# A change to a kernel

A Trainium2 kernel in raw Bass. Each change is traced through the code before it is run; then its result is given, and at the end why.

## The inputs

The reference program's inputs, by name, type and shape:

~~~text
x: float32 [4, 256, 256]
itok_BxS_13_99985: int32 [4, 256]
ctx_2048: float32 [4, 256, 256]
L0_attn_Wq: float32 [256, 256]
L0_attn_Wk: float32 [256, 256]
L0_attn_Wv: float32 [256, 256]
L0_attn_Wo: float32 [256, 256]
L0_attn_Wg1: float32 [256, 16]
L0_attn_Wg2: float32 [16, 256]
L0_attn_norm_weight: float32 [256]
L0_ffn_conv_w: float32 [256, 2]
L0_ffn_Wq: float32 [256, 128]
L0_ffn_Wk: float32 [256, 128]
L0_ffn_Wv: float32 [256, 256]
L0_ffn_Wg: float32 [256, 256]
L0_ffn_router_w: float32 [16, 16, 2]
L0_ffn_Wout: float32 [256, 256]
~~~

## The kernel

This version passes the check below. Parts that the changes do not touch are left out, as marked.

~~~python
from contextlib import ExitStack
import numpy as np
import concourse.bass as bass
from concourse import mybir
ALU = mybir.AluOpType
ACT = mybir.ActivationFunctionType
AX = mybir.AxisListType
F32 = mybir.dt.float32
I32 = mybir.dt.int32
P = 128
B, S, D = 4, 256, 256
TILES = B * S // P
KT = D // P
H, HD = 16, 16
HK = 8
L = B
E = 4
VOCAB = 12500
PER_EXPERT = VOCAB // E
LN_EPS, RMS_EPS = 1e-5, 1e-6
C_IDENT = 0
C_CAUSAL = C_IDENT + P
C_ROPE = C_CAUSAL + P
# ... lines 24 to 30 stand in the diff
C_END = C_SLOT + P
SLOTS = 7
ITEMS = [(0, 2), (2, 4), (4, 6), (6, 7)]
GROUPS = [(0, 0, 2), (0, 2, 4), (1, 0, 2), (1, 2, 3), (1, 3, 4)]
LATE = len(GROUPS) - 2
def shape_constants():
    c = np.zeros((P, C_END), np.float32)
    p = np.arange(P)
# ... lines 39 to 47 stand in the diff
        ang = (positions.astype(np.float32)[:, None] * theta[None, :]).astype(np.float64)
        cos, sin = np.cos(ang), np.sin(ang)
        return np.stack([np.concatenate([cos, cos], -1), np.concatenate([-sin, sin], -1)], 1)
    for half in range(2):
        c[:, C_ROPE + half * 2 * HD:C_ROPE + (half + 1) * 2 * HD] = rope(p + P * half, HD).reshape(P, -1)
    c[:, C_DECAY:C_DECAY + H] = np.exp(-slope[None, :] * (p[:, None] - 64.0))
    c[:, C_DECAY + H:C_DECAY + 2 * H] = np.exp(-slope[None, :] * (64.0 - p[:, None]))
    for n in range(4):
        c[:, C_HEAD + n] = p // HD % 4 == n
    c[:, C_ROPE2:C_ROPE2 + L * 2 * HK] = rope(-np.arange(L), HK).reshape(1, -1)
    c[:, C_TRIL:C_TRIL + L * L * H] = np.repeat(np.tril(np.ones((L, L))).reshape(-1), H)[None]
# ... lines 59 to 61 left out
def decoder_block(nc, x, tokens, ctx, wq, wk, wv, wo, wg1, wg2, norm_w, conv_w, fwq, fwk, fwv, fwg, router, fwout,
                  consts, out):
    stack = ExitStack()
    with stack:
        def sb(name, shape, dt=F32):
            return stack.enter_context(nc.sbuf_tensor(name, shape, dt))
        bank = [stack.enter_context(nc.psum_tensor(f"bank{i}", [P, 512], F32)) for i in range(8)]
        made = {}
        def S_(name):
            if name not in made:
                made[name] = stack.enter_context(nc.semaphore(name))
            return made[name]
        con = sb("con", [P, C_END])
        x_sb = sb("x_sb", [P, TILES, D])
# ... lines 76 to 84 stand in the diff
        ctxT = sb("ctxT", [P, E, KT, D])
        slot_w = sb("slot_w", [P, SLOTS, KT, D])
        ones = sb("ones", [P, P])
        tok_c = sb("tok_c", [P, B, 2], I32)
        tok_f = sb("tok_f", [P, B, 2])
        ge = sb("ge", [P, B, 2, E - 1])
        onehot = sb("onehot", [P, B, 2, E])
        ranks = sb("ranks", [P, B, 2, E])
        over = sb("over", [P, 2, E, 4])
        tiles_of = sb("tiles_of", [P, 2, E])
        first = sb("first", [P, 2, E])
        pos_f = sb("pos_f", [P, B, 2])
        pos = sb("pos", [P, B, 2], I32)
        before = sb("before", [P, 2, E - 1, SLOTS])
        slot_f = sb("slot_f", [P, 2, SLOTS])
        slot_e = sb("slot_e", [P, 2, SLOTS], I32)
# ... lines 101 to 106 left out
        gate = sb("gate", [P, TILES, D])
        qk = sb("qk", [P, 2, 2 * D])
        rcos = sb("rcos", [P, 2, 2 * D])
        rsin = sb("rsin", [P, 2, 2 * D])
# ... lines 111 to 116 stand in the diff
        oT = sb("oT", [P, 2, 512])
        og = sb("og", [P, 4, D])
        osq = sb("osq", [P, 2, D])
# ... lines 120 to 125 left out
        agg = sb("agg", [P, 3, TILES, 2])
        rstd = sb("rstd", [P, 3, TILES])
        shift = sb("shift", [P, 3, TILES])
        newton = sb("newton", [P, 3, L * H])
        h1 = sb("h1", [P, TILES, D])
        xs = sb("xs", [P, SLOTS, D])
# ... lines 132 to 134 left out
        ys = qkr
        yg = sb("yg", [P, L, D])
# ... lines 137 to 143 stand in the diff
        ys_d = [nc.dram_tensor(f"ys_d{c}", (SLOTS * P, D), F32) for c in range(2)]
        x2 = sb("x2", [P, 2, D])
        h2 = h1
        prev = qk[:, 1, :].rearrange("p (c k n) -> p c k n", c=2, k=KT)
        after = qx[:, :, :, :, :].rearrange("p b k h n -> p (b k h n)")
# ... lines 149 to 153 left out
        keys = [xT[:, :, :].rearrange("p k n -> p (k n)"), rope_tab[:, :, :, :].rearrange("p f a n -> p (f a n)")]
        fo = w_qk[:, :, :].rearrange("p k n -> p (k n)")
        fg = gate
# ... lines 157 to 178 left out
        ident = con[:, C_IDENT:C_IDENT + P]
        causal = con[:, C_CAUSAL:C_CAUSAL + P]
        rope_c = con[:, C_ROPE:C_ROPE + 4 * HD].rearrange("p (f c d) -> p f c d", f=2, c=2)
        decay = con[:, C_DECAY:C_DECAY + 2 * H].rearrange("p (c h) -> p c h", c=2)
        rope2 = con[:, C_ROPE2:C_ROPE2 + L * 2 * HK].rearrange("p (l c d) -> p l c d", l=L, c=2)
# ... lines 184 to 189 stand in the diff
            return ap.rearrange("p (h e) -> p h e", e=e)
        def two(ap):
            return ap.rearrange("p (k n) -> p k n", k=KT)
# ... lines 193 to 206 left out
        def _(eng):
            eng.dma_start(con[:, :], consts).then_inc(S_("consts_in"), 16)
            for g in range(TILES // 2):
                if g == 1:
                    eng.dma_start(w_v[:, :, :], rows(wv)).then_inc(S_("wv_in"), 16)
# ... lines 212 to 214 left out
            eng.dma_start(w_o[:, :, :], rows(wo)).then_inc(S_("wo_in"), 16)
            eng.dma_start(ctx_sb[:, :, :, :], ctx.rearrange("e (k p) d -> p e k d", p=P)).then_inc(S_("ctx_in"), 16)
            eng.dma_start(f_w1[:, :, 0:128], rows(fwq)).then_inc(S_("f_in"), 16)
            eng.dma_start(f_w1[:, :, 384:512], rows(fwk)).then_inc(S_("f_in"), 16)
            eng.dma_start(f_w1[:, :, 128:384], rows(fwv)).then_inc(S_("f_in"), 16)
            eng.dma_start(f_w2[:, :, 0:D], rows(fwg)).then_inc(S_("f_in"), 16)
            eng.dma_start(f_out[:, :, :], rows(fwout)).then_inc(S_("f_in"), 16)
            eng.dma_start(cw[:, :, :], rows(conv_w)).then_inc(S_("f_in"), 16)
            eng.dma_start(rt[:, :, :, :].rearrange("p h e r -> p (h e r)"),
                          router.rearrange("h e r -> (h e r)").partition_broadcast(P)).then_inc(S_("f_in"), 16)
# ... lines 225 to 267 stand in the diff
                    for qk_ in range(2):
                        eng.tensor_tensor(
                            heads(rope_tab[:, half, cs, qk_ * D:(qk_ + 1) * D]),
                            rope_c[:, half, cs, :].unsqueeze(1).to_broadcast([P, H, HD]),
                            decay[:, qk_, :].unsqueeze(2).to_broadcast([P, H, HD]),
                            ALU.mult).then_inc(S_("rope_tab"), 1)
            def sine_part(i):
# ... lines 275 to 278 left out
                src = qk[:, i % 2, :].rearrange("p (h s d) -> p h s d", s=2, d=HD // 2)
                dst = rsin[:, i % 2, :].rearrange("p (h s d) -> p h s d", s=2, d=HD // 2)
                tab = rope_tab[:, i // L, 1, :].rearrange("p (h s d) -> p h s d", s=2, d=HD // 2)
                for s in range(2):
                    eng.tensor_tensor(dst[:, :, s, :], src[:, :, 1 - s, :], tab[:, :, s, :], ALU.mult)\
                       .then_inc(S_("sine"), 1)
            def scale_o(i):
# ... lines 286 to 288 left out
                eng.tensor_tensor(heads(on[:, i % 2, :]), heads(og[:, i % 4, :]),
                                  ors[:, i // 2 % 2, i % 2, :].unsqueeze(2).to_broadcast([P, H, HD]), ALU.mult)\
# ... lines 291 to 320 left out
            def ln_scale(n, i):
                ln_rstd(n, i)
                eng.wait_ge(S_(f"ln{n}_rstd"), 2 * i + 2)
                eng.tensor_scalar(shift[:, n, i:i + 1], agg[:, n, i, 0:1], rstd[:, n, i:i + 1], -1.0,
                                  ALU.mult, ALU.mult).then_inc(S_(f"ln{n}_shift"), 1)
            def scatter(j):
# ... lines 327 to 331 left out
                eng.indirect_dma_start(xs_d[c][:, :], bass.IndirectOffsetOnAxis(ap=pos[:, l, c:c + 1], axis=0),
                                       h1[:, j, :], None).then_inc(S_(f"scattered{c}"), 16)
# ... lines 334 to 353 left out
            def route_weights(g):
# ... lines 355 to 377 left out
                eng.tensor_tensor(sm, sm, tril[:, l0:l1, 0:l1, :], ALU.mult).then_inc(S_("same"), 1)
# ... lines 379 to 489 left out
            root_of_last(2)
            root_of_last(3)
# ... lines 492 to 501 stand in the diff
               .then_inc(S_("tok_in"), 16)
            def silu_qk(i):
# ... lines 504 to 507 left out
            def copy_v(i):
# ... lines 509 to 514 left out
                eng.activation(v_sb[:, i % 3, :, 0:HD], heads(bank[1][:, 0:D]), ACT.Copy).then_inc(S_("v_copied"), 1)
            def expand_q(i):
                eng.wait_ge(S_("qkT_made"), i + 1)
                if i >= 2:
                    eng.wait_ge(S_("scores_made"), 4 * (i - 1))
                    eng.wait_ge(S_("o_made"), 4 * (i - 1))
# ... lines 521 to 526 stand in the diff
                    eng.wait_ge(S_("scores_made"), 4 * (i - 1))
                eng.activation(kT[:, i % 2, :, :], two(bank[7][:, 0:D]), ACT.Copy).then_inc(S_("kT_copied"), 1)
# ... lines 529 to 541 left out
            def copy_ctxT(n):
                eng.wait_ge(S_("ctxT_made"), n + 1)
                eng.activation(ctxT[:, n, :, :], bank[3 + n % 2][:, :].rearrange("p (k d) -> p k d", k=KT), ACT.Copy)\
                   .then_inc(S_("ctxT_copied"), 1)
            def copy_oT(i):
# ... lines 547 to 549 left out
                eng.activation(oT[:, i % 2, :], bank[5][:, :], ACT.Copy).then_inc(S_("oT_copied"), 1)
            def copy_onT(i):
                eng.wait_ge(S_("onT_made"), i + 1)
# ... lines 553 to 561 stand in the diff
                if i == 0:
                    for n in range(E):
                        copy_ctxT(n)
                if i + 1 < TILES:
                    silu_qk(i + 1)
                if i + 1 < TILES:
# ... lines 568 to 576 left out
            def copy_xsT(n):
                s0, s1 = ITEMS[n % len(ITEMS)]
                eng.wait_ge(S_("xsT_made"), n + 1)
                if n >= 2:
                    eng.wait_ge(S_("z_made"), n - 1)
                eng.activation(xsT[:, n % 2, :, 0:s1 - s0, :],
                               bank[7][:, :].rearrange("p (k s n) -> p k s n", k=KT, s=2)[:, :, 0:s1 - s0, :], ACT.Copy)\
                   .then_inc(S_("xsT_copied"), 1)
            def silu_z(n):
                s0, s1 = ITEMS[n % len(ITEMS)]
# ... lines 587 to 589 left out
                eng.activation(zsil[:, n % 2, 0:(s1 - s0) * D], bank[0][:, 0:(s1 - s0) * D], ACT.Silu)\
                   .then_inc(S_("z_silu"), 1)
            def copy_ys(n):
                s0, s1 = ITEMS[n % len(ITEMS)]
                eng.wait_ge(S_("y_made"), n + 1)
                if n >= 2:
                    eng.wait_ge(S_(f"ys_stored{(n - 2) % len(ITEMS)}"), 16 * ((n - 2) // len(ITEMS) + 1))
# ... lines 597 to 599 left out
                eng.dma_start(ys_d[n // len(ITEMS)][s0 * P:s1 * P, :].rearrange("(s q) d -> q s d", q=P),
                              ys[:, n % 2, 0:(s1 - s0) * D].rearrange("p (s d) -> p s d", d=D))\
                   .then_inc(S_(f"ys_stored{n % len(ITEMS)}"), 16)
# ... lines 603 to 612 left out
            def copy_step(j):
                l, c = j % L, j // L
                eng.wait_ge(S_("f2_made"), j + 1)
                eng.activation(fd[:, c, l, :], bank[5][:, D:D + H], ACT.Copy).then_inc(S_("d_copied"), 1)
# ... lines 617 to 625 left out
                eng.activation(fv[:, c, l, :], bank[6][:, P:3 * P], ACT.Copy).then_inc(S_("fv_copied"), 1)
                if l < 2:
                    eng.wait_ge(S_("f3_made"), 2 * c + l + 1)
                    eng.activation(keys[c][:, (4 * l + 2) * P:(4 * l + 4 - l) * P], bank[2 * (1 - c)][:, 0:(2 - l) * P],
                                   ACT.Copy)\
# ... lines 631 to 641 left out
            def copy_fT(g):
# ... lines 643 to 647 left out
                eng.activation(fT[:, 0:n, :, :].rearrange("p l k n -> p (l k n)"), bank[1][:, 0:n * D], ACT.Copy)\
                   .then_inc(S_("fT_copied"), 1)
            def step_in(j):
                silu_conv(j)
                if j % L < L - 1:
# ... lines 653 to 673 stand in the diff
            copy_ctxT(0)
            copy_ctxT(1)
# ... lines 676 to 798 left out
            finish(5)
            finish(6)
# ... lines 801 to 815 stand in the diff
                ins.then_inc(S_("dve_chain"), 1)
                eng.wait_ge(S_("dve_chain"), chain[0])
            def mark_experts():
                eng.wait_ge(S_("tok_in"), 16)
                link(eng.tensor_copy(tok_f[:, :, :], tok_c[:, :, :]))
                for e in range(1, E):
                    link(eng.tensor_scalar(ge[:, :, :, e - 1], tok_f[:, :, :], float(e * PER_EXPERT), None, ALU.is_ge))
                eng.tensor_scalar(onehot[:, :, :, 0], ge[:, :, :, 0], -1.0, 1.0, ALU.mult, ALU.add)\
                   .then_inc(S_("onehot"), 1)
                eng.tensor_tensor(onehot[:, :, :, 1:E - 1], ge[:, :, :, 0:E - 2], ge[:, :, :, 1:E - 1], ALU.subtract)\
                   .then_inc(S_("onehot"), 1)
                eng.tensor_copy(onehot[:, :, :, E - 1], ge[:, :, :, E - 2]).then_inc(S_("onehot"), 1)
            def place_tokens():
                eng.wait_ge(S_("ranked"), 1)
                rank = bank[6][:, 0:TILES * E].rearrange("p (b c e) -> p b c e", b=B, c=2)
                total = bank[6][:, TILES * E:TILES * E + 2 * E].rearrange("p (c e) -> p c e", c=2)
# ... lines 832 to 835 left out
                link(eng.tensor_scalar(first[:, :, 0:1], tiles_of[:, :, 0:1], 0.0, None, ALU.mult))
                for e in range(1, E):
                    link(eng.tensor_tensor(first[:, :, e:e + 1], first[:, :, e - 1:e], tiles_of[:, :, e - 1:e], ALU.add))
                link(eng.scalar_tensor_tensor(out=ranks[:, :, :, :],
                                              in0=first[:, :, :].unsqueeze(1).to_broadcast([P, B, 2, E]),
                                              scalar=float(P), in1=rank, op0=ALU.mult, op1=ALU.add))
                link(eng.tensor_tensor(ranks[:, :, :, :], ranks[:, :, :, :], onehot[:, :, :, :], ALU.mult))
# ... lines 843 to 848 left out
                eng.tensor_copy(slot_e[:, :, :], slot_f[:, :, :]).then_inc(S_("slots_known"), 1)
            def inverse_root(dst, src, n, scale, eps, done):
                v, a = newton[:, 0, 0:n], newton[:, 1, 0:n]
                link(eng.tensor_scalar(v, src, scale, eps, ALU.mult, ALU.add))
                link(eng.tensor_scalar(dst.bitcast(I32), v.bitcast(I32), -0.5, float(0x5f3759df), ALU.mult, ALU.add))
                for step in range(3):
                    link(eng.scalar_tensor_tensor(out=a, in0=v, scalar=-0.5, in1=dst, op0=ALU.mult, op1=ALU.mult))
                    link(eng.tensor_tensor(a, a, dst, ALU.mult))
                    last = eng.scalar_tensor_tensor(out=dst, in0=a, scalar=1.5, in1=dst, op0=ALU.add, op1=ALU.mult)
                    if step < 2:
                        link(last)
                last.then_inc(S_(done), 1)
            def rope_cos(i):
                eng.wait_ge(S_("qk_silu"), i + 1)
                eng.wait_ge(S_("rope_tab"), 4 * (i // L + 1))
                eng.tensor_tensor(rcos[:, i % 2, :], qk[:, i % 2, :], rope_tab[:, i // L, 0, :], ALU.mult)\
                   .then_inc(S_("cosine"), 1)
            def rope_add(i):
# ... lines 867 to 872 left out
                eng.tensor_tensor(qkr[:, i % 2, :], rcos[:, i % 2, :], rsin[:, i % 2, :], ALU.add)\
                   .then_inc(S_("roped"), 1)
            def mask_scores(i, g):
# ... lines 876 to 878 left out
                eng.tensor_tensor(probs[:, i % 2, 4 * g:4 * g + 4, :],
                                  bank[3 + g % 2][:, :].rearrange("p (h n) -> p h n", h=4),
# ... lines 881 to 896 stand in the diff
                eng.wait_ge(S_("o_squared"), i + 1)
                if i >= 4 and i % 2 == 0:
                    eng.wait_ge(S_("o_rstd"), i // 2 - 1)
                eng.tensor_reduce(oms[:, i // 2 % 2, i % 2, :], heads(osq[:, i % 2, :]), AX.X, ALU.add)\
                   .then_inc(S_("o_ms"), 1)
            def root_o(n):
# ... lines 903 to 905 left out
                inverse_root(ors[:, n % 2, :, :].rearrange("p i h -> p (i h)"),
                             oms[:, n % 2, :, :].rearrange("p i h -> p (i h)"), 2 * H, 1.0 / HD, RMS_EPS, "o_rstd")
# ... lines 908 to 927 left out
            def centre_values(k):
                eng.wait_ge(S_("wd"), KT)
                link(eng.tensor_reduce(wv_sum[:, k, :], heads(f_w1[:, k, 128:384]), AX.X, ALU.add))
                eng.scalar_tensor_tensor(out=heads(f_w1[:, k, 128:384]),
                                         in0=wv_sum[:, k, :].unsqueeze(2).to_broadcast([P, H, HD]),
                                         scalar=-1.0 / HD, in1=heads(f_w1[:, k, 128:384]),
                                         op0=ALU.mult, op1=ALU.add).then_inc(S_("wv_centred"), 1)
# ... lines 935 to 958 left out
            def activate(n):
                s0, s1 = ITEMS[n % len(ITEMS)]
# ... lines 961 to 964 left out
                eng.tensor_tensor(aT[:, n % 2, 0:s1 - s0, :, :].rearrange("p s f n -> p (s f n)"), zsil[:, n % 2, 0:m],
                                  bank[0][:, 0:m], ALU.mult).then_inc(S_("activated"), 1)
# ... lines 967 to 973 left out
            def conv_step(j):
# ... lines 975 to 978 left out
                for k in range(KT):
# ... lines 980 to 982 left out
                    else:
                        eng.wait_ge(S_("prev"), prev_of(j - 1) + k + 1)
                        eng.scalar_tensor_tensor(out=conv[:, j % 2, k, :], in0=bank[h2_bank(j)][:, k * P:(k + 1) * P],
                                                 scalar=cw[:, k, 1:2], in1=prev[:, (j - 1) % 2, k, :],
                                                 op0=ALU.mult, op1=ALU.add).then_inc(S_("conv"), 1)
# ... lines 988 to 1002 left out
            def pair_weights(g):
# ... lines 1004 to 1013 left out
                eng.tensor_tensor(wg, sm, coef[:, 0:n * H].rearrange("p (l h) -> p l h", l=n).unsqueeze(2)
                                  .to_broadcast([P, n, l1, H]), ALU.mult).then_inc(S_("weights"), 1)
            def weigh_pairs(g):
# ... lines 1017 to 1021 left out
                for l in range(l0, l1):
                    a, b = pair(l), pair(l + 1)
                    eng.tensor_tensor(amat[:, a * H:b * H].rearrange("p (m h) -> p m h", h=H),
                                      dots[:, a * H:b * H].rearrange("p (m h) -> p m h", h=H),
                                      wg[:, l - l0, 0:l + 1, :], ALU.mult).then_inc(S_("amat"), 1)
# ... lines 1027 to 1057 left out
            def head_var(g):
                c, l0, l1 = GROUPS[g]
                eng.wait_ge(S_("f_sq"), g + 1)
                eng.tensor_reduce(fvar[:, l0 * H:l1 * H], heads(fsq[:, l0 * D:l1 * D]), AX.X, ALU.add)\
                   .then_inc(S_("f_var"), 1)
            def head_rstd(g0, g1):
                c, l0, l1 = GROUPS[g0][0], GROUPS[g0][1], GROUPS[g1][2]
                s = slice(l0 * H, l1 * H)
# ... lines 1066 to 1068 left out
                inverse_root(frs[:, s], fvar[:, s], (l1 - l0) * H, 1.0 / HD, LN_EPS, "f_rstd")
            def residual3(g):
                c, l0, l1 = GROUPS[g]
                eng.wait_ge(S_("fout_made"), L * c + l1)
                for l in range(l0, l1):
                    j = L * c + l
                    if j >= 4:
                        eng.wait_ge(S_("out_done"), j - 3)
                    eng.tensor_tensor(x3[:, j % 4, :], bank[4][:, (l - l0) * D:(l - l0 + 1) * D], h2[:, j, :],
# ... lines 1078 to 1087 stand in the diff
            copy_xT(4)
            copy_xT(5)
            rope_cos(0)
# ... lines 1091 to 1239 left out
        def _(eng):
            def transpose2(dst, src):
                for k in range(KT):
                    last = eng.transpose(dst[:, k * P:(k + 1) * P], src[:, k * P:(k + 1) * P], ident)
                return last
            def project(dst, lhsT, w):
# ... lines 1246 to 1257 stand in the diff
                eng.wait_ge(S_(f"x_in{t // 2}"), 16)
# ... lines 1259 to 1271 stand in the diff
                else:
                    eng.wait_ge(S_("qk_silu"), i)
                eng.wait_ge(S_("xT_copied"), max(i, 1) + 1)
                project(bank[0][:, :], xT[:, :, i * P:(i + 1) * P], w_qk[:, :, :]).then_inc(S_("qk_made"), 1)
            def proj_v(i):
# ... lines 1277 to 1279 left out
                    eng.wait_ge(S_("v_copied"), i)
                if i >= 3:
# ... lines 1282 to 1306 stand in the diff
            def scores(i, f):
                eng.wait_ge(S_("q_expanded"), 4 * i + 4)
                eng.wait_ge(S_("kT_copied"), i + 1)
                for half in range(2):
                    done = 4 * i + 2 * f + half
                    if done >= 2:
# ... lines 1313 to 1318 stand in the diff
                               start=True, stop=True).then_inc(S_("scores_made"), 1)
            def attend(i, g):
                if g == 0:
# ... lines 1322 to 1338 stand in the diff
                                      probs[:, i % 2, h, :], start=(i < L), stop=True)
                last.then_inc(S_("o_made"), 1)
            def make_state(i):
# ... lines 1342 to 1349 stand in the diff
                eng.wait_ge(S_("oT_copied"), i + 1)
                eng.wait_ge(S_("v_copied"), min(i + 3, TILES))
                if i:
                    eng.wait_ge(S_("gated"), i)
                for g in range(4):
                    last = eng.transpose(bank[1][:, g * P:(g + 1) * P], oT[:, i % 2, g * P:(g + 1) * P], ident)
                last.then_inc(S_("o_back"), 1)
# ... lines 1357 to 1364 stand in the diff
                    for r in range(KT):
                        last = eng.transpose(bank[3 + n % 2][:, k * D + r * P:k * D + (r + 1) * P],
                                             ctx_sb[:, n, r, k * P:(k + 1) * P], ident)
                last.then_inc(S_("ctxT_made"), 1)
            def rank_tokens():
                flat = onehot[:, :, :, :].rearrange("p b c e -> p (b c e)")
                n, m = TILES * E, 2 * E
                eng.wait_ge(S_("ones"), 1)
                eng.wait_ge(S_("onehot"), 3)
                eng.wait_ge(S_("xT_copied"), TILES)
# ... lines 1375 to 1377 left out
                for b in range(B):
                    last = eng.matmul(bank[6][:, n:n + m], ones[:, :], flat[:, b * m:(b + 1) * m],
                                      start=(b == 0), stop=(b == B - 1))
                last.then_inc(S_("ranked"), 1)
            def attention_round(i):
                turn_q(i)
                turn_k(i)
                if i == 0:
                    for n in range(E):
# ... lines 1387 to 1411 left out
            def project_o(i):
# ... lines 1413 to 1415 left out
                project(bank[6][:, D:2 * D], onT[:, i % 2, :, :], w_o[:, :, :]).then_inc(S_("wo_made"), 1)
            def turn_slots(n):
                c, m = n // len(ITEMS), n % len(ITEMS)
                s0, s1 = ITEMS[m]
                eng.wait_ge(S_(f"xs_in{m}"), 16 * (c + 1))
                if n:
                    eng.wait_ge(S_("xsT_copied"), n)
                else:
                    eng.wait_ge(S_("kT_copied"), TILES)
                for q in range(s0, s1):
                    for k in range(KT):
                        a = (2 * k + q - s0) * P
                        last = eng.transpose(bank[7][:, a:a + P], xs[:, q, k * P:(k + 1) * P], ident)
                last.then_inc(S_("xsT_made"), 1)
            def slots_up(n):
                c, m = n // len(ITEMS), n % len(ITEMS)
                s0, s1 = ITEMS[m]
# ... lines 1433 to 1435 left out
                else:
                    eng.wait_ge(S_("qk_silu"), TILES)
                for q in range(s0, s1):
                    eng.wait_ge(S_(f"slot_w{q}"), 16 * (c + 1))
                    for f in range(KT):
                        a = (2 * (q - s0) + f) * P
                        for k in range(KT):
                            last = eng.matmul(bank[0][:, a:a + P], slot_w[:, q, k, f * P:(f + 1) * P],
                                              xsT[:, n % 2, k, q - s0, :], start=(k == 0), stop=(k == KT - 1))
                last.then_inc(S_("z_made"), 1)
            def slots_down(n):
                m = n % len(ITEMS)
                s0, s1 = ITEMS[m]
# ... lines 1449 to 1451 left out
                else:
                    eng.wait_ge(S_("probs"), 4 * TILES)
                for q in range(s0, s1):
                    for f in range(KT):
                        last = eng.matmul(bank[3][:, (q - s0) * D:(q - s0 + 1) * D], aT[:, n % 2, q - s0, f, :],
                                          slot_w[:, q, f, :], start=(f == 0), stop=(f == KT - 1))
                last.then_inc(S_("y_made"), 1)
            def transpose_h2(j):
                eng.wait_ge(S_("h2_done"), j + 1)
                if j == 0:
                    eng.wait_ge(S_("q_expanded"), 4 * TILES)
# ... lines 1463 to 1466 left out
                else:
                    eng.wait_ge(S_("conv"), 2 * (j - 1))
                    eng.wait_ge(S_("prev"), prev_of(j - 1))
                    if j == L + 1:
                        eng.wait_ge(S_("xsT_copied"), 2 * len(ITEMS))
                transpose2(bank[h2_bank(j)], h2[:, j, :]).then_inc(S_("h2T_made"), 1)
            def project_step(j):
# ... lines 1474 to 1477 left out
                else:
                    eng.wait_ge(S_("turned"), 4 * KT * 3)
                    eng.wait_ge(S_("wd"), 2)
                    eng.wait_ge(S_("oT_copied"), TILES)
                n = D + H + (P if l < 3 else 0)
                project(bank[5][:, 0:n], uT[:, j % 2, :, :], f_w2[:, :, 0:n]).then_inc(S_("f2_made"), 1)
                if j:
                    eng.wait_ge(S_("fv_copied"), j)
                else:
                    eng.wait_ge(S_("wv_centred"), 2)
                    eng.wait_ge(S_("ln0_sum"), TILES)
                project(bank[6][:, :], uT[:, j % 2, :, :], f_w1[:, :, :]).then_inc(S_("f1_made"), 1)
                if l < 2:
# ... lines 1491 to 1493 left out
                    elif j == L:
                        eng.wait_ge(S_("activated"), 2 * len(ITEMS))
                    else:
                        eng.wait_ge(S_("fk_copied"), keys_of(j))
                    project(bank[2 * (1 - j // L)][:, 0:(2 - l) * P], uT[:, j % 2, :, :], f_w3[:, :, 0:(2 - l) * P])\
                        .then_inc(S_("f3_made"), 1)
            def transpose_f(g):
# ... lines 1501 to 1504 left out
                else:
                    eng.wait_ge(S_("gated"), TILES)
# ... lines 1507 to 1509 left out
            def project_out(g):
                c, l0, l1 = GROUPS[g]
                eng.wait_ge(S_("fT_copied"), g + 1)
                if g:
                    eng.wait_ge(S_("ln2_sum"), L * c + l0)
# ... lines 1515 to 1550 stand in the diff
            turn_q(2)
            make_state(1)
# ... lines 1553 to 1701 left out
def kernel(**inputs):
# ... lines 1703 to 1708 left out
    for name in _INS:
        a = _np.ascontiguousarray(inputs[name])
        arrays[f"in_{name}"] = a
        args.append(nc.dram_tensor(f"in_{name}", a.shape, _mybir.dt.from_np(a.dtype), kind="ExternalInput").ap())
    c = shape_constants()
    arrays["shape_constants"] = c
    args.append(nc.dram_tensor("shape_constants", c.shape, _mybir.dt.float32, kind="ExternalInput").ap())
    args.append(nc.dram_tensor("out", (B, S, D), _mybir.dt.float32, kind="ExternalOutput").ap())
# ... lines 1717 to 1719 left out
~~~

## The check

Each version is built for the chip and then run in the instruction-level simulator with its race detector on. The run must end, and the outputs must be finite and agree with the reference within bounds. A version can fail by a data race, a semaphore race, a deadlock, NaN or inf, wrong values, a read of memory that it has not written, or a refusal by the build. The simulator fills memory that was never written with NaN and refuses most reads of bytes that still belong to an earlier tile.

## Change 1, to the kernel above

~~~diff
--- before.py
+++ after.py
@@ -24,7 +24,7 @@
 C_DECAY = C_ROPE + 2 * 2 * HD
 C_HEAD = C_DECAY + 2 * H
 C_CHUNK = C_HEAD + 4
-C_ROPE2 = C_CHUNK + 2 * KT
+C_ROPE2 = C_CHUNK + H
 C_TRIL = C_ROPE2 + L * 2 * HK
 C_POW = C_TRIL + L * L * H
 C_SLOT = C_POW + 1
@@ -39,9 +39,8 @@
     c[:, C_IDENT:C_IDENT + P] = np.eye(P)
     c[:, C_CAUSAL:C_CAUSAL + P] = p[None, :] >= p[:, None]
     slope = 2.0 ** (-8.0 * (np.arange(H) + 1.0) / H)
-    for f in range(KT):
-        for half in range(2):
-            c[:, C_CHUNK + 2 * f + half] = np.exp(-slope * P)[f * (H // KT) + p // HD] * (p // 64 == half)
+    for h in range(H):
+        c[:, C_CHUNK + h] = np.exp(-slope * P)[h] * (p // HD == h % (H // KT))
     def rope(positions, dim):
         half = dim // 2
         theta = (np.float32(10000.0) ** (-2.0 * np.arange(half, dtype=np.float32) / np.float32(dim))).astype(np.float32)
@@ -76,9 +75,9 @@
         xT = sb("xT", [P, KT, B * S])
         w_qk = sb("w_qk", [P, KT, 2 * D])
         w_v = sb("w_v", [P, KT, D])
-        w_g1 = sb("w_g1", [P, KT, HD])
-        w_g2 = sb("w_g2", [HD, D])
-        w_g = sb("w_g", [P, KT, D])
+        w_g1 = sb("w_g1", [P, KT, 32])
+        w_g2 = sb("w_g2", [64, D])
+        xg = sb("xg", [64, 2, 2, P])
         w_o = sb("w_o", [P, KT, D])
         nw = sb("nw", [P, KT])
         ctx_sb = sb("ctx_sb", [P, E, KT, D])
@@ -111,6 +110,7 @@
         qkr = sb("qkr", [P, 2, 2 * D])
         v_sb = sb("v_sb", [P, 3, H, 32])
         qx = sb("qx", [P, 2, KT, 4, P])
+        qp = sb("qp", [P, 2, KT, P])
         kT = sb("kT", [P, 2, KT, P])
         probs = sb("probs", [P, 2, H, P])
         state = sb("state", [P, B, KT, D])
@@ -137,7 +137,6 @@
         spare = yg[:, :, :].rearrange("p l n -> p (l n)")
         rt = spare[:, 0:512].rearrange("p (h e r) -> p h e r", h=H, r=2)
         wk_sin = spare[:, 512:768].rearrange("p (k n) -> p k n", k=KT)
-        w_g1T = spare[0:HD, 768:1024]
         rdiff = sb("rdiff", [P, D])
         wv_sum = sb("wv_sum", [P, KT, H])
         xs_d = [nc.dram_tensor(f"xs_d{c}", (SLOTS * P, D), F32) for c in range(2)]
@@ -184,6 +183,7 @@
         tril = con[:, C_TRIL:C_TRIL + L * L * H].rearrange("p (l m h) -> p l m h", l=L, m=L)
         half_neg = con[:, C_POW:C_POW + 1]
         count = con[:, C_SLOT:C_SLOT + P]
+        chunk = con[:, C_CHUNK:C_CHUNK + H]
         def rows(w):
             return w.rearrange("(k p) n -> p k n", p=P)
         def heads(ap, e=HD):
@@ -225,43 +225,62 @@
             eng.wait_ge(S_("zeros"), 2)
             for c in range(2):
                 eng.dma_start(xs_d[c][:, :].rearrange("(s q) d -> q s d", q=P), xs[:, :, :]).then_inc(S_("xs_zeroed"), 16)
+            chosen = []
             def expert_of(c, s):
                 return eng.value_load(slot_e[0:1, c, s:s + 1], min_val=0, max_val=E - 1)
             def fetch_expert(s, e):
                 eng.dma_start(slot_w[:, s, :, :], ctxT[:, bass.ds(e, 1), :, :].rearrange("p o k n -> p (o k) n"))\
                    .then_inc(S_(f"slot_w{s}"), 16)
-            def load_slots(c, m):
-                s0, s1 = ITEMS[m]
-                eng.wait_ge(S_(f"scattered{c}"), 16 * L)
-                if c:
-                    eng.wait_ge(S_("xsT_made"), m + 1)
-                eng.dma_start(xs[:, s0:s1, :], xs_d[c][s0 * P:s1 * P, :].rearrange("(s q) d -> q s d", q=P))\
-                   .then_inc(S_(f"xs_in{m}"), 16)
-            eng.wait_ge(S_("slots_known"), 1)
-            eng.wait_ge(S_("ctxT_copied"), E)
-            for s in range(SLOTS):
+            def fetch_first(s):
+                if s == 0:
+                    eng.wait_ge(S_("slots_known"), 1)
+                    eng.wait_ge(S_("ctxT_copied"), E)
                 fetch_expert(s, expert_of(0, s))
-            for m in range(len(ITEMS)):
-                load_slots(0, m)
-            chosen = [expert_of(1, s) for s in range(SLOTS)]
-            for m in range(len(ITEMS)):
-                if m == len(ITEMS) - 1:
-                    for k in range(len(ITEMS)):
-                        load_slots(1, k)
+            def choose_second():
+                eng.wait_ge(S_("slots_known"), 1)
+                for s in range(SLOTS):
+                    chosen.append(expert_of(1, s))
+            def fetch_second(m):
                 eng.wait_ge(S_("y_made"), m + 1)
                 for s in range(*ITEMS[m]):
                     fetch_expert(s, chosen[s])
-            for j in range(TILES):
+            def load_first(m):
+                s0, s1 = ITEMS[m]
+                eng.wait_ge(S_("scattered0"), 16 * L)
+                eng.dma_start(xs[:, s0:s1, :], xs_d[0][s0 * P:s1 * P, :].rearrange("(s q) d -> q s d", q=P))\
+                   .then_inc(S_(f"xs_in{m}"), 16)
+            def load_second(m):
+                s0, s1 = ITEMS[m]
+                eng.wait_ge(S_("scattered1"), 16 * L)
+                eng.wait_ge(S_("xsT_made"), m + 1)
+                eng.dma_start(xs[:, s0:s1, :], xs_d[1][s0 * P:s1 * P, :].rearrange("(s q) d -> q s d", q=P))\
+                   .then_inc(S_(f"xs_in{m}"), 16)
+            def store_out(j):
                 c, b = j // L, j % L
                 eng.wait_ge(S_("out_done"), j + 1)
                 eng.dma_start(out[b, c * P:(c + 1) * P, :], y[:, j, :]).then_inc(S_("stored"), 16)
+            for s in range(SLOTS):
+                fetch_first(s)
+            for m in range(len(ITEMS)):
+                load_first(m)
+            choose_second()
+            for m in range(len(ITEMS) - 1):
+                fetch_second(m)
+            for m in range(len(ITEMS)):
+                load_second(m)
+            fetch_second(len(ITEMS) - 1)
+            for j in range(TILES):
+                store_out(j)
             eng.wait_ge(S_("stored"), 16 * TILES)
         @block.gpsimd
         def _(eng):
             def clear():
+                eng.memset(w_g1[:, :, :], 0.0).then_inc(S_("wg_zeros"), 1)
+                eng.memset(w_g2[:, :], 0.0).then_inc(S_("wg_zeros"), 1)
                 eng.memset(v_sb[:, :, :, :], 0.0).then_inc(S_("zeros"), 1)
                 eng.memset(xs[:, :, :], 0.0).then_inc(S_("zeros"), 1)
                 eng.memset(ones[:, :], 1.0).then_inc(S_("ones"), 1)
+                eng.memset(state[:, :, :, :], 0.0).then_inc(S_("state_zeros"), 1)
             def rope_table(half):
                 eng.wait_ge(S_("consts_in"), 16)
                 for cs in range(2):
@@ -492,10 +511,12 @@
             root_of_last(4)
         @block.scalar
         def _(eng):
-            eng.dma_start(w_g1[:, :, :], rows(wg1)).then_inc(S_("wg1_in"), 16)
-            eng.dma_start(w_g2[:, :], wg2).then_inc(S_("wg2_in"), 16)
             eng.dma_start(w_qk[:, :, 0:D], rows(wq)).then_inc(S_("wqk_in"), 16)
             eng.dma_start(w_qk[:, :, D:2 * D], rows(wk)).then_inc(S_("wqk_in"), 16)
+            eng.wait_ge(S_("wg_zeros"), 2)
+            eng.dma_start(w_g1[:, :, 0:HD], rows(wg1), allow_slow_non_contiguous=True).then_inc(S_("wg1_in"), 16)
+            for half in range(2):
+                eng.dma_start(w_g2[32 * half:32 * half + HD, :], wg2).then_inc(S_("wg2_in"), 16)
             eng.dma_start(nw[:, :], norm_w.rearrange("(k p) -> p k", p=P), allow_slow_non_contiguous=True)\
                .then_inc(S_("wo_in"), 16)
             eng.dma_start(tok_c[:, :, :], tokens.rearrange("b (c p) -> p b c", p=P), allow_slow_non_contiguous=True)\
@@ -521,6 +542,8 @@
                 for n in range(4):
                     eng.activation(qx[:, i % 2, :, n, :], two(bank[2][:, 0:2 * P]), ACT.Copy,
                                    scale=con[:, C_HEAD + n:C_HEAD + n + 1]).then_inc(S_("q_expanded"), 1)
+                if i >= L:
+                    eng.activation(qp[:, i % 2, :, :], two(bank[2][:, 0:2 * P]), ACT.Copy).then_inc(S_("q_plain"), 1)
             def copy_kT(i):
                 eng.wait_ge(S_("kT_made"), i + 1)
                 if i >= 2:
@@ -553,9 +576,15 @@
                 if i >= 2:
                     eng.wait_ge(S_("wo_made"), i - 1)
                 eng.activation(onT[:, i % 2, :, :], two(bank[6][:, 0:D]), ACT.Copy).then_inc(S_("onT_copied"), 1)
-            def sigmoid_gate(t):
-                eng.wait_ge(S_("gate_made"), t + 1)
-                eng.activation(gate[:, t, :], bank[4 + t % 2][:, 0:D], ACT.Sigmoid).then_inc(S_("gate_sig"), 1)
+            def copy_low(c):
+                eng.wait_ge(S_("low_made"), c + 1)
+                eng.activation(xg[:, c, :, :], two(bank[3][0:64, c * D:(c + 1) * D]), ACT.Copy)\
+                   .then_inc(S_("low_copied"), 1)
+            def sigmoid_gate(c):
+                eng.wait_ge(S_("gate_made"), c + 1)
+                for half in range(2):
+                    eng.activation(gate[:, L * c:L * c + L, :].rearrange("p (m a) n -> p a m n", a=2)[:, half, :, :],
+                                   two(bank[4 + half][:, :]), ACT.Sigmoid).then_inc(S_("gate_sig"), 1)
             def attention_round(i):
                 expand_q(i)
                 copy_kT(i)
@@ -653,21 +682,17 @@
                     keep_prev(j)
             copy_v(0)
             silu_qk(0)
-            sigmoid_gate(0)
             silu_qk(1)
-            sigmoid_gate(1)
-            sigmoid_gate(2)
             copy_kT(0)
             silu_qk(2)
-            sigmoid_gate(3)
             expand_q(0)
+            copy_low(0)
+            copy_low(1)
+            sigmoid_gate(0)
+            sigmoid_gate(1)
             silu_qk(3)
             copy_v(1)
-            sigmoid_gate(4)
-            sigmoid_gate(5)
             expand_q(1)
-            sigmoid_gate(6)
-            sigmoid_gate(7)
             copy_kT(1)
             silu_qk(4)
             copy_v(2)
@@ -801,15 +826,9 @@
             finish(7)
         @block.vector
         def _(eng):
-            def copy_wg1T():
-                eng.wait_ge(S_("wg1T_made"), 1)
-                eng.tensor_copy(w_g1T[:, :], bank[2][0:HD, 0:D]).then_inc(S_("wg1T_copied"), 1)
             def copy_xT(t):
                 eng.wait_ge(S_("xT_made"), t + 1)
                 eng.tensor_copy(xT[:, :, t * P:(t + 1) * P], two(bank[x_bank(t)][:, 0:2 * P])).then_inc(S_("xT_copied"), 1)
-            def copy_wg():
-                eng.wait_ge(S_("wg_made"), 1)
-                eng.tensor_copy(w_g[:, :, :].rearrange("p k n -> p (k n)"), bank[3][:, :]).then_inc(S_("wg_copied"), 1)
             chain = [0]
             def link(ins):
                 chain[0] += 1
@@ -881,16 +900,16 @@
                                   causal.unsqueeze(1).to_broadcast([P, 4, P]), ALU.mult).then_inc(S_("probs"), 1)
             def decay_state(b):
                 eng.wait_ge(S_("state_made"), b + 1)
-                for f in range(KT):
-                    for half in range(2):
-                        n, a = 2 * f + half, half * P
-                        eng.tensor_scalar(state[:, b, f, a:a + P], bank[7][:, n * P:(n + 1) * P],
-                                          con[:, C_CHUNK + n:C_CHUNK + n + 1], None, ALU.mult).then_inc(S_("state"), 1)
+                eng.wait_ge(S_("state_zeros"), 1)
+                eng.tensor_tensor(heads(state[:, b, :, :].rearrange("p f n -> p (f n)"), 32)[:, :, 0:HD],
+                                  heads(bank[7][:, 0:D]), chunk.unsqueeze(2).to_broadcast([P, H, HD]), ALU.mult)\
+                   .then_inc(S_("state"), 1)
             def gate_o(i):
                 eng.wait_ge(S_("o_back"), i + 1)
                 if i >= 4:
                     eng.wait_ge(S_("o_normed"), i - 3)
                     eng.wait_ge(S_("o_squared"), i - 3)
+                eng.wait_ge(S_("gate_sig"), 2 * (i // L) + 2)
                 eng.tensor_tensor(heads(og[:, i % 4, :]), heads(bank[1][:, :], 32)[:, :, 0:HD],
                                   heads(gate[:, i, :]), ALU.mult).then_inc(S_("gated"), 1)
             def sum_o(i):
@@ -1078,10 +1097,8 @@
                                       ALU.add).then_inc(S_("ln2_sum"), 1)
                 for l in range(l0, l1):
                     ln_stats(2, L * c + l, x3[:, l, :])
-            copy_wg1T()
             copy_xT(0)
             copy_xT(1)
-            copy_wg()
             copy_xT(2)
             copy_xT(3)
             mark_experts()
@@ -1246,12 +1263,6 @@
                 for k in range(KT):
                     last = eng.matmul(dst, lhsT[:, k, :], w[:, k, :], start=(k == 0), stop=(k == KT - 1))
                 return last
-            def turn_wg1():
-                eng.wait_ge(S_("consts_in"), 16)
-                eng.wait_ge(S_("wg1_in"), 16)
-                for k in range(KT):
-                    last = eng.transpose(bank[2][0:HD, k * P:(k + 1) * P], w_g1[:, k, :], ident)
-                last.then_inc(S_("wg1T_made"), 1)
             def transpose_x(t):
                 if t == 0:
                     eng.wait_ge(S_("consts_in"), 16)
@@ -1259,13 +1270,6 @@
                 if t >= 4:
                     eng.wait_ge(S_("xT_copied"), t - 1)
                 transpose2(bank[x_bank(t)], x_sb[:, t, :]).then_inc(S_("xT_made"), 1)
-            def make_wg():
-                eng.wait_ge(S_("wg2_in"), 16)
-                eng.wait_ge(S_("wg1T_copied"), 1)
-                for k in range(KT):
-                    last = eng.matmul(bank[3][:, k * D:(k + 1) * D], w_g1T[:, k * P:(k + 1) * P], w_g2[:, :],
-                                      start=True, stop=True)
-                last.then_inc(S_("wg_made"), 1)
             def proj_qk(i):
                 if i == 0:
                     eng.wait_ge(S_("wqk_in"), 32)
@@ -1282,25 +1286,37 @@
                     eng.wait_ge(S_("gated"), i - 2)
                 eng.wait_ge(S_("xT_copied"), max(i, 1) + 1)
                 project(bank[1][:, 0:D], xT[:, :, i * P:(i + 1) * P], w_v[:, :, :]).then_inc(S_("v_made"), 1)
-            def proj_gate(t):
-                if t == 0:
-                    eng.wait_ge(S_("wg_copied"), 1)
-                eng.wait_ge(S_("xT_copied"), t + 1)
-                if t >= 2:
-                    eng.wait_ge(S_("gate_sig"), t - 1)
-                project(bank[4 + t % 2][:, 0:D], xT[:, :, t * P:(t + 1) * P], w_g[:, :, :]).then_inc(S_("gate_made"), 1)
+            def gate_low(c):
+                eng.wait_ge(S_("wg1_in"), 16)
+                eng.wait_ge(S_("xT_copied"), L * (c + 1))
+                for b in range(L):
+                    t = L * c + b
+                    for k in range(KT):
+                        last = eng.matmul(bank[3][32 * (b % 2):32 * (b % 2) + 32, c * D + b // 2 * P:c * D + (b // 2 + 1) * P],
+                                          w_g1[:, k, :], xT[:, k, t * P:(t + 1) * P],
+                                          start=(k == 0), stop=(k == KT - 1))
+                last.then_inc(S_("low_made"), 1)
+            def proj_gate(c):
+                eng.wait_ge(S_("wg2_in"), 32)
+                eng.wait_ge(S_("low_copied"), c + 1)
+                if c:
+                    eng.wait_ge(S_("gate_sig"), 2)
+                for m in range(2):
+                    for half in range(2):
+                        rows_ = slice(32 * half, 32 * half + 32)
+                        last = eng.matmul(bank[4 + half][:, m * D:(m + 1) * D], xg[rows_, c, m, :], w_g2[rows_, :],
+                                          start=True, stop=True)
+                last.then_inc(S_("gate_made"), 1)
             def turn_q(i):
                 eng.wait_ge(S_("roped"), i + 1)
                 if i:
                     eng.wait_ge(S_("q_expanded"), 4 * i)
-                else:
-                    eng.wait_ge(S_("wg1T_copied"), 1)
                 transpose2(bank[2], qkr[:, i % 2, 0:D]).then_inc(S_("qkT_made"), 1)
             def turn_k(i):
                 eng.wait_ge(S_("roped"), i + 1)
                 if i:
                     eng.wait_ge(S_("kT_copied"), i)
-                    eng.wait_ge(S_("state"), 2 * KT * min(i, L))
+                    eng.wait_ge(S_("state"), min(i, L))
                 else:
                     eng.wait_ge(S_("xT_copied"), TILES)
                 transpose2(bank[7], qkr[:, i % 2, D:2 * D]).then_inc(S_("kT_made"), 1)
@@ -1313,6 +1329,7 @@
                         eng.wait_ge(S_("probs"), done - 1)
                     else:
                         eng.wait_ge(S_("ctxT_copied"), 4)
+                        eng.wait_ge(S_("gate_sig"), 4)
                     rows_ = slice(64 * half, 64 * half + 64)
                     eng.matmul(bank[3 + half][:, :], kT[rows_, i % 2, f, :],
                                qx[rows_, i % 2, f, :, :].rearrange("p h n -> p (h n)"),
@@ -1322,17 +1339,15 @@
                     if i:
                         eng.wait_ge(S_("oT_copied"), i)
                     else:
-                        eng.wait_ge(S_("gate_sig"), TILES)
+                        eng.wait_ge(S_("gate_sig"), 4)
                     eng.wait_ge(S_("v_copied"), i + 1)
                     if i >= L:
-                        eng.wait_ge(S_("state"), 2 * KT * (i - L + 1))
+                        eng.wait_ge(S_("state"), i - L + 1)
+                        eng.wait_ge(S_("q_plain"), i - L + 1)
                 eng.wait_ge(S_("probs"), 4 * i + g + 1)
                 if i >= L:
-                    for n in range(4):
-                        h = 4 * g + n
-                        eng.matmul(bank[5][32 * n:32 * n + 32, g * P:(g + 1) * P],
-                                   state[:, i - L, h // 8, 32 * (h % 8):32 * (h % 8) + 32],
-                                   qx[:, i % 2, h // 8, n, :], start=True, stop=False)
+                    eng.matmul(bank[5][:, g * P:(g + 1) * P], state[:, i - L, g // 2, P * (g % 2):P * (g % 2) + P],
+                               qp[:, i % 2, g // 2, :], start=True, stop=False)
                 for n in range(4):
                     h = 4 * g + n
                     last = eng.matmul(bank[5][32 * n:32 * n + 32, g * P:(g + 1) * P], v_sb[:, i % 3, h, :],
@@ -1342,8 +1357,8 @@
                 eng.wait_ge(S_("kT_copied"), i + 1)
                 eng.wait_ge(S_("v_copied"), i + 1)
                 for f in range(KT):
-                    last = eng.matmul(bank[7][:, f * D:(f + 1) * D], qkr[:, i % 2, D + f * P:D + (f + 1) * P],
-                                      v_sb[:, i % 3, 8 * f:8 * f + 8, :].rearrange("p h e -> p (h e)"),
+                    last = eng.matmul(bank[7][:, f * P:(f + 1) * P], qkr[:, i % 2, D + f * P:D + (f + 1) * P],
+                                      v_sb[:, i % 3, 8 * f:8 * f + 8, 0:HD],
                                       start=True, stop=True)
                 last.then_inc(S_("state_made"), 1)
             def turn_back(i):
@@ -1357,8 +1372,8 @@
             def turn_expert(n):
                 if n == 0:
                     eng.wait_ge(S_("ctx_in"), 16)
-                    eng.wait_ge(S_("gate_sig"), TILES)
-                    eng.wait_ge(S_("wg_copied"), 1)
+                    eng.wait_ge(S_("gate_sig"), 4)
+                    eng.wait_ge(S_("low_copied"), 2)
                 if n >= 2:
                     eng.wait_ge(S_("ctxT_copied"), n - 1)
                 for k in range(KT):
@@ -1515,36 +1530,30 @@
                 for l in range(l0, l1):
                     project(bank[4][:, (l - l0) * D:(l - l0 + 1) * D], fT[:, l - l0, :, :], f_out[:, :, :])\
                         .then_inc(S_("fout_made"), 1)
-            turn_wg1()
             transpose_x(0)
             transpose_x(1)
-            make_wg()
             proj_v(0)
             transpose_x(2)
             transpose_x(3)
             proj_qk(0)
             transpose_x(4)
             transpose_x(5)
-            proj_gate(0)
             proj_qk(1)
             transpose_x(6)
             transpose_x(7)
-            proj_gate(1)
-            proj_gate(2)
             turn_k(0)
             proj_qk(2)
-            proj_gate(3)
             turn_q(0)
             make_state(0)
             rank_tokens()
+            gate_low(0)
+            gate_low(1)
+            proj_gate(0)
+            proj_gate(1)
             proj_qk(3)
             turn_q(1)
             proj_v(1)
-            proj_gate(4)
-            proj_gate(5)
             proj_qk(4)
-            proj_gate(6)
-            proj_gate(7)
             turn_k(1)
             proj_v(2)
             turn_expert(0)
~~~

### Trace

1. Hunks in order.
- C_CHUNK grows from 4 to 16 columns; its fill becomes one column per head.
- `w_g1` is `[P, KT, 32]`, `w_g2` `[64, D]`, `w_g` becomes `xg` `[64,2,2,P]`; `qp` is added; `w_g1T` goes; `chunk` view is added.
- The sync queue's fetches, loads and stores are regrouped into functions.
- gpsimd `clear` gains memsets of `w_g1`, `w_g2`, `state` (`wg_zeros`, `state_zeros`).
- Scalar: weight DMAs move behind `wg_zeros`; `expand_q` gains the `qp` copy (`q_plain`); `copy_low` and a two-bank `sigmoid_gate` (banks 3, 4, 5) appear; order changes.
- Vector: `copy_wg1T` and `copy_wg` go; `decay_state` becomes one op; `gate_o` waits `gate_sig`.
- Tensor: `turn_wg1`, `make_wg` go; `gate_low` (bank 3) and a new `proj_gate` (banks 4, 5); `state` counts, `attend`, `make_state`, `turn_expert` and order change.

2. Constants. Column `C_CHUNK + h` holds head h's decay where `p // HD == h % 8`. H // KT is 8, so this is a block-diagonal mask, and `C_ROPE2 = C_CHUNK + H` leaves 16 columns for it. Closed. Space: -2048 for `w_g`, +2048 `xg`, +2048 `qp`, +128 `w_g1`, +48 constants is about 2.2 KiB per partition; the full total cannot be formed.

3. Sync queue. First trips: `fetch_first(0)` waits `slots_known` and `ctxT_copied` 4, then fetches all seven. Then load_first 0..3, choose_second, fetch_second 0, 1, 2, load_second 0..3, fetch_second(3), stores. The removed loop performed the same four loads when m was 3, before the `y_made` 4 wait. The sequence is unchanged apart from a `slots_known` wait already met. Closed.

4. Padded weights. Could padding be NaN? Both memsets increment `wg_zeros`; scalar does `eng.wait_ge(S_("wg_zeros"), 2)` before filling columns 0:16 of `w_g1` and rows 0:16 and 32:48 of `w_g2`. Two `wg2_in` increments make 32, and `proj_gate` waits 32. Every padded byte is zero before use. Closed by the wait of 2.

5. Indices of the gate path. For c=0, b=3: out is `bank[3][32:64, 128:256]`, K=128, M=32, N=128. `copy_low(0)` moves `bank[3][0:64, 0:256]` to `xg[:, 0, :, :]`, all 64 rows written. `proj_gate(0)` with m=1, half=1 uses rows 32:64 and writes `bank[5][:, 256:512]`; sigmoid's `(m a)` split sends it to tile 2*1+1=3. Correct. For c=1, b=0: tile 4, columns 256:384. Row tiles 0 and 32 write different banks, 4 and 5. Closed.

6. Order of the gate path. PE: `gate_low(0)`, `gate_low(1)`, `proj_gate(0)`, `proj_gate(1)`. `proj_gate(1)` waits `gate_sig` 2, which sigmoid(0) gives before banks 4 and 5 are rewritten. Is bank 3 treated likewise? `gate_low(1)` waits only
`eng.wait_ge(S_("wg1_in"), 16)` and `eng.wait_ge(S_("xT_copied"), L * (c + 1))`, that is 8, which `rank_tokens` has already waited for. So PE runs straight from chunk 0 to chunk 1, writing `bank[3][0:64, 256:512]`.
Meanwhile `copy_low(0)` on ScalarE waits `eng.wait_ge(S_("low_made"), c + 1)`, that is 1, and reads `bank[3][0:64, 0:256]`. `low_made` reaches 1 at the end of `gate_low(0)`. Nothing delays the read until `low_made` 2, and nothing holds `gate_low(1)` until `low_copied` 1.
The columns are disjoint, but the bank and the quadrants 0 and 1 are the same. The Trainium skill's page on PSUM says a TensorE write and a ScalarE read on one bank and quadrant collide even at disjoint columns, and that the hardware does not arbitrate. This is an unordered bank conflict.

7. Does ScalarE's own order hide it? Before `copy_low(0)` it runs `expand_q(0)`, which needs `qkT_made` 1 from `turn_q(0)`. PE does that before `make_state(0)`, `rank_tokens` and `gate_low(0)`. ScalarE may thus be waiting at `low_made` 1 when `gate_low(1)` starts. No semaphore makes it late. The conflict stands as possible on timing and unordered on every schedule.

8. State. `make_state` writes `bank[7][:, f*128:(f+1)*128]` from 8 heads by 16; head h falls at columns 16h. The rhs is now a three-dimensional pattern, 8 by 16 with step 32, which fits an operand's start address and step/count pairs. `decay_state` multiplies by `chunk` into the first 16 of each 32 columns, after `eng.wait_ge(S_("state_zeros"), 1)`, so the other 16 are zeros. `state` now rises by 1 per batch; `turn_k` waits `min(i, L)` and `attend` waits `i - L + 1`. Counts agree.

9. `attend` for i=4, g=3: state columns f=1, 128:256 are heads 12..15 at 32n. The product starts all four quadrants of the 128 columns; the four column matmuls then use `start=(i < L)`, False, and add. Because the state is block-diagonal, unmasked `qp` yields only each head's own sum. Values agree.

10. `qp` and bank 2. The copy comes after the four that raise `q_expanded`, and `turn_q(i)` waits only `4 * i` of that count. Could `turn_q(5)` overwrite bank 2 while qp of 4 reads it? `scores` or `attend` of round 4 placed before it on PE would order it, through `kT_copied` or `q_plain`. The placement is in lines left out, so this stays open as a second possible race. `qp` slot reuse itself is held by `o_made` `4 * (i - 1)`.

11. Removed waits and deadlock. The waits on `wg1T_copied` and `wg_copied` leave with their only writers; `turn_expert(0)` takes `low_copied` 2 and `gate_sig` 4 instead, and `scores` takes `gate_sig` 4. ScalarE's order copy_low(0), copy_low(1), sigmoid(0), sigmoid(1), silu(3) matches PE's order, where `proj_qk(3)` follows `proj_gate(1)`. `gate_o` waits 2 for tiles 0..3 and 4 for 4..7, and sigmoid gives two increments per chunk. No cycle in the printed lines.

12. Weighing. Arithmetic, padding and counts hold. The unordered use of bank 3 by `gate_low(1)` and `copy_low(0)` is met early and rests on printed waits; the bank 2 question is later and unsettled. The forecast is a data race reported as a bank conflict in bank 3; the remaining doubt is whether the detector flags disjoint columns of one bank.

Verdict before the run: it fails with a data race (chance of passing: 35 in 100).

### Result

The version failed with a data race.

~~~text
PsumBankConflict: PSUM bank conflict (core 0): Activation READ(bank3) and the earlier PE WRITE(bank3) both use PSUM bank 3, partitions 0-31, and nothing orders them: the earlier instruction is PE instruction #52 and engine Activation is only synchronized with PE instructions through #46.
Prior Instruction I-2216 :  PE Matmult out=[dt.float32@bank3_set+384:[[512, 32], [1, 128]]] in=[dt.float32@xT_set+1792:[[2048, 128], [1, 128]], dt.float32@w_g1_set+32:[[64, 128], [1, 32]]] start_tensor_calc=False stop_tensor_calc=True tile_size=(128, 32) tile_position=(0, 0) 
Current Instruction I-820 : ACT Activation wait:S[low_made]>=1 out=[dt.float32@xg_set:[[512, 64], [1, 256]]] in=[dt.float32@bank3_set:[[512, 64], [1, 256]], 0, 1, 0] func=ActivationFunctionType.Copy  update:S[low_copied]++1
~~~

## Trying a fix

Step 6 found it: PE #52 is `gate_low(1)`'s sixth matmul (`xT_set+1792`, tile 6), and #46, hence, ends `gate_low(0)`. A repair must hold chunk 1 until `low_copied` reaches 1. Step 10's bank 2 release has the same slip, so `q_plain` guards its printed rewrites.

~~~diff
--- before.py
+++ after.py
@@ -1290,4 +1290,6 @@
                 eng.wait_ge(S_("wg1_in"), 16)
                 eng.wait_ge(S_("xT_copied"), L * (c + 1))
+                if c:
+                    eng.wait_ge(S_("low_copied"), c)
                 for b in range(L):
                     t = L * c + b
@@ -1312,4 +1314,6 @@
                 if i:
                     eng.wait_ge(S_("q_expanded"), 4 * i)
+                if i > L:
+                    eng.wait_ge(S_("q_plain"), i - L)
                 transpose2(bank[2], qkr[:, i % 2, 0:D]).then_inc(S_("qkT_made"), 1)
             def turn_k(i):
@@ -1476,4 +1480,5 @@
                 if j == 0:
                     eng.wait_ge(S_("q_expanded"), 4 * TILES)
+                    eng.wait_ge(S_("q_plain"), TILES - L)
                 elif j <= L:
                     eng.wait_ge(S_("conv"), 2 * j)
~~~

The read of `copy_low(0)` now ends before `gate_low(1)` writes, and that copy needs only `gate_low(0)` and earlier PE work, so no cycle forms. Each `q_plain` count follows directly behind the `q_expanded` count already awaited, so those waits add none either. No memory is added. The risk left is a later conflict or wrong count in unprinted lines that the first stop hid; passing is likely. Chance of passing: 80 in 100.

The patched version passed the check.

The pass confirms the patch as a whole; it was not run on a chip. The `low_copied` wait cures the bank 3 conflict and gives up overlap of `gate_low(1)` with `copy_low(0)`. It is not the only repair: a `copy_low(0)` that waited for `low_made` 2 would also order the pair, so "must hold chunk 1" was too strict. No run tested the `q_plain` waits alone, so they may add order already present. "Step 10's bank 2 release has the same slip" is unproven, and the wait in `transpose_h2` guesses at `h2_bank`, whose definition is left out.

## Why change 1 failed

The Trainium skill's PSUM page gives the rule: a TensorE write and a ScalarE read at once in one bank and quadrant collide even at disjoint columns. If they overlap on a chip, it raises an error and the read mostly returns wrong data; how often they would overlap was not measured. Before the change, `make_wg` filled bank 3 once, and `turn_expert(0)` waited for `wg_copied` before rewriting it.

The trace in hindsight. The forecast was right. Step 6 decided it, and step 7 rightly found no semaphore that hides the conflict. The result settles step 12's doubt: the detector flags disjoint columns of one bank.

Step 10 rested on left-out lines and stays open. In the patched version `turn_q(5)` waits for the first `qp` copy, so that order no longer rests on left-out lines. Whether the failing version would have raced on bank 2 was not tested.

To carry over. When a change lets one engine fill a PSUM bank in two batches while another engine reads the first, check that the second batch's writes and that read are ordered, in either direction, wherever they share a bank and quadrant, because disjoint columns do not separate them.
